# Hand-managed ring of eight PSUM banks, with scores batched per half-slice and attention steps rescheduled

A Trainium2 kernel in Tile, reviewed for correctness before it was run.

## The reference

~~~python
import numpy as np
import jax
import jax.numpy as jnp
def _softmax(x, axis=-1):
    return jax.nn.softmax(x, axis=axis)
def _gelu(x):
    return jax.nn.gelu(x, approximate=True)
def _silu(x):
    return jax.nn.silu(x)
def _sigmoid(x):
    return jax.nn.sigmoid(x)
def _layernorm(x, axis=-1, eps=1e-5):
    m = jnp.mean(x, axis=axis, keepdims=True)
    v = jnp.var(x, axis=axis, keepdims=True)
    return (x - m) / jnp.sqrt(v + eps)
def _scatter_add(tgt, idx, src, axis=0):
    return tgt.at[idx].add(src)
def _segment_sum(src, seg, n):
    return jax.ops.segment_sum(src, seg, n)
kernel_name = 'mk_adj_preln_d1_adj_768_0c56ca'
def setup_inputs(seed: int = 0):
    np.random.seed(seed)
    _w = jnp.asarray
    def _rec_inputs():
        import jax
        import jax.numpy as jnp
        _gk = jax.random.key(seed)
        x = -0.0001538 + 1 * jax.random.normal(jax.random.fold_in(_gk, 1), (128, 128, 768), jnp.float32)
        _a = jax.random.bernoulli(jax.random.fold_in(_gk, 2), 0.125, (128, 128, 128))
        _af = _a.astype(jnp.float32)
        _af = _af * jax.random.uniform(jax.random.fold_in(_gk, 3), (128, 128, 128), jnp.float32, 0.05, 0.999992)
        adj = _af
        return x, adj
    x, adj = _rec_inputs()
    def _L0_gnn_setup():
        import jax, jax.numpy as jnp
        import numpy as np
        B, N, D, H = (8, 1024, 768, 12)
        HD = D // H
        def _split_heads(x):
            b, n, _ = x.shape
            return x.reshape(b, n, H, HD).transpose(0, 2, 1, 3)
        key = jax.random.key(seed)
        ks = jax.random.split(key, 10)
        input_graph = jax.random.normal(ks[0], (B, N, D), dtype=jnp.float32)
        u = jax.random.uniform(ks[1], (B, N, N), dtype=jnp.float32)
        keep = jax.random.uniform(ks[2], (B, N, N)) < 0.15
        adj = jnp.where(keep, u, 0.0)
        s = 1.0 / np.sqrt(D)
        Wq = jax.random.normal(ks[3], (D, D), dtype=jnp.float32) * s
        bq = jnp.zeros((D,), dtype=jnp.float32)
        Wk = jax.random.normal(ks[4], (D, D), dtype=jnp.float32) * s
        bk = jnp.zeros((D,), dtype=jnp.float32)
        Wv = jax.random.normal(ks[5], (D, D), dtype=jnp.float32) * s
        bv = jnp.zeros((D,), dtype=jnp.float32)
        beta = jnp.asarray(0.1, dtype=jnp.float32)
        return {'input_graph': input_graph, 'adj': adj, 'Wq': Wq, 'bq': bq, 'Wk': Wk, 'bk': bk, 'Wv': Wv, 'bv': bv, 'beta': beta}
    _L0_gnn_all = _L0_gnn_setup()
    _L0_gnn_in = {k: v for k, v in _L0_gnn_all.items() if k in ('Wq', 'bq', 'Wk', 'bk', 'Wv', 'bv', 'beta', )}
    del _L0_gnn_all
    return {
        "x": x,
        "adj": adj,
        "L0_gnn_Wq": _L0_gnn_in["Wq"],
        "L0_gnn_bq": _L0_gnn_in["bq"],
        "L0_gnn_Wk": _L0_gnn_in["Wk"],
        "L0_gnn_bk": _L0_gnn_in["bk"],
        "L0_gnn_Wv": _L0_gnn_in["Wv"],
        "L0_gnn_bv": _L0_gnn_in["bv"],
        "L0_gnn_beta": _L0_gnn_in["beta"],
    }
def reference(x, adj, L0_gnn_Wq, L0_gnn_bq, L0_gnn_Wk, L0_gnn_bk, L0_gnn_Wv, L0_gnn_bv, L0_gnn_beta):
    import jax
    import jax.numpy as jnp
    def _L0_gnn_ref(input_graph, adj, Wq, bq, Wk, bk, Wv, bv, beta):
        import jax, jax.numpy as jnp
        import numpy as np
        B, N, D, H = (8, 1024, 768, 12)
        HD = D // H
        def _split_heads(x):
            b, n, _ = x.shape
            return x.reshape(b, n, H, HD).transpose(0, 2, 1, 3)
        q = _split_heads(input_graph @ Wq + bq)
        k = _split_heads(input_graph @ Wk + bk)
        v = _split_heads(input_graph @ Wv + bv)
        scores = jnp.einsum('bhqd,bhkd->bhqk', q, k) / jnp.sqrt(jnp.asarray(HD, input_graph.dtype))
        adj_e = adj[:, None, :, :]
        scores = scores + beta * adj_e
        scores = jnp.where(adj_e > 0, scores, jnp.asarray(-9000000000000000.0, scores.dtype))
        probs = jax.nn.softmax(scores, axis=-1)
        out = jnp.einsum('bhqk,bhkd->bhqd', probs, v)
        return out.transpose(0, 2, 1, 3).reshape(input_graph.shape[0], input_graph.shape[1], D)
    h = jnp.maximum(_layernorm(x, axis=-1), 0.0)
    x = x + _L0_gnn_ref(h, adj, L0_gnn_Wq, L0_gnn_bq, L0_gnn_Wk, L0_gnn_bk, L0_gnn_Wv, L0_gnn_bv, L0_gnn_beta)
    return x
~~~

## The kernel before

This version passed the check below.

~~~python
import math
from contextlib import ExitStack
import concourse.bass as bass
import concourse.tile as tile
from concourse import mybir
from concourse.masks import make_identity
from concourse._compat import with_exitstack
F32 = mybir.dt.float32
I32 = mybir.dt.int32
U8 = mybir.dt.uint8
AF = mybir.ActivationFunctionType
ALU = mybir.AluOpType
AX = mybir.AxisListType
P = 128
HEADS = 12
GRP = 4
EPS = 1e-5
MASKED = -9000000000000000.0
SCORE_CAP = 60.0
BIAS_CAP = 20.0
SUM_CAP = 1e15
TINY = 1e-30
@with_exitstack
def kernel_body(
    ctx: ExitStack,
    tc: tile.TileContext,
    x: bass.AP,
    adj: bass.AP,
    wq: bass.AP,
    bq: bass.AP,
    wk: bass.AP,
    bk: bass.AP,
    wv: bass.AP,
    bv: bass.AP,
    beta: bass.AP,
    out: bass.AP,
):
    nc = tc.nc
    keep = ctx.enter_context(tc.tile_pool(name="keep", bufs=1))
    bad = keep.tile([1, 1], I32, name="bad")
    args = (x, adj, wq, bq, wk, bk, wv, bv, beta, out)
    direct(tc, *args, bad)
    again = nc.values_load(bad[0:1, 0:1])
    with tc.If(again > 0):
        general(tc, *args)
PRODUCTS = (
    ("S9", "T9", "c", (((1, 1), -1),)),
    ("A10", "T12", "a", (((1, 0), -1),)),
    ("S10", "T10", "b", (((1, 0), 1),)),
    ("S2", "T2", "c", (((0, 1), -1),)),
    ("S8", "B12", "d", (((1, 1), -1), ((1, 2), 1))),
    ("S6", "T6", "a", (((0, 0), -1),)),
    ("S3", "B01", "c", (((0, 2), -1),)),
    ("S7", "T7", "b", (((0, 0), 1),)),
    ("A12", "T4", "d", (((1, 0), -1),)),
    ("S14", "B21", "c", (((0, 1), 1),)),
    ("S0", "T0", "a", (((0, 2), 1),)),
    ("A01", "T13", "b", (((0, 1), 1),)),
    ("A02", "T1", "c", (((0, 0), 1),)),
    ("S5", "B22", "a", (((1, 2), 1),)),
    ("S11", "T11", "b", (((1, 1), 1),)),
)
SUMS_A = (
    ("S9", "A01", "A10", 1), ("S10", "A11", "A12", 1), ("S2", "A10", "A00", -1), ("S8", "A10", "A11", 1),
    ("S6", "S2", "A02", 1), ("S3", "A00", "A01", 1), ("S7", "A01", "S10", -1), ("S14", "S7", "A02", 1),
    ("S0", "A00", "A02", -1), ("S5", "A12", "S6", -1), ("S11", "A11", "A01", -1),
)
SUMS_B = (
    ("T9", "-B01", "B12", -1), ("T2", "B01", "B02", 1), ("T2", "T2", "B22", 1), ("T10", "B10", "B12", 1),
    ("T0", "B00", "B02", 1), ("T12", "-B00", "B12", -1), ("T6", "T0", "B22", 1), ("T7", "T10", "B21", -1),
    ("T1", "T6", "B20", 1), ("T1", "T1", "B21", -1), ("T4", "T10", "B20", -1), ("T11", "B11", "B12", 1),
    ("T11", "T11", "B21", -1), ("T13", "B11", "B01", -1), ("T13", "T13", "T10", -1),
)
HOME = {"B00": "T12", "B10": "T10", "B02": "T0", "B20": "T4", "B11": "T13"}
SLICES = ("qk0", "v", "qk1")
LAST = (0, 1, 2, 3, 5, 7, 6, 10, 11, 9, 4, 12, 8, 13, 14)
HT_AT = {"A01": 0, "A00": 1, "A11": 2, "A02": 3, "A10": 4, "A12": 9}
SUMS_AT = (5, 9, 6, 6, 7, 8, 9, 10, 11, 13, 14)
@with_exitstack
def direct(ctx, tc, x, adj, wq, bq, wk, bk, wv, bv, beta, out, bad):
    nc = tc.nc
    B, N, D = x.shape
    HD = D // HEADS
    NC = D // P
    NG = B // GRP
    W = GRP * N
    H2 = W // 2
    VH = D // 2
    VE = HD + 1
    ISCALE = math.sqrt(HD)
    SQ = 32
    NB = P // SQ
    QD = D // NB
    assert N == P and 2 * HD == P and B % GRP == 0 and W == 512 and NC == 6 and GRP == 4
    const = ctx.enter_context(tc.tile_pool(name="const", bufs=1))
    work = ctx.enter_context(tc.tile_pool(name="work", bufs=4))
    stat = ctx.enter_context(tc.tile_pool(name="stat", bufs=4))
    psum = ctx.enter_context(tc.tile_pool(name="psum", bufs=4, space=bass.MemoryType.PSUM))
    xg, A, biasT, vt, qk = {}, {}, {}, {}, {}
    def load_x(G, g, engines):
        t = xg[G, g] = work.tile([P, NB, QD], F32, tag="x", name=f"x_{G}_{g}")
        src = x[G * GRP + g].rearrange("(b i) (a f) -> a i b f", i=SQ, a=NB)
        for a in range(NB):
            engines[a % len(engines)].dma_start(t[a * SQ:(a + 1) * SQ], src[a])
    for g in range(GRP):
        load_x(0, g, (nc.sync, nc.scalar))
    ident = const.tile([P, P], F32, name="ident")
    make_identity(nc, ident)
    fold = const.tile([P, SQ], F32, name="fold")
    nc.vector.tensor_reduce(fold, ident.rearrange("p (a i) -> p i a", i=SQ), AX.X, ALU.add)
    mean8 = const.tile([P, NB, SQ], F32, name="mean8")
    made = nc.vector.tensor_scalar(mean8, fold[:, None, :].to_broadcast([P, NB, SQ]), -0.125, None, op0=ALU.mult)
    nhalf = const.tile([P, 1], F32, name="nhalf")
    nc.gpsimd.memset(nhalf, -0.5)
    ones = const.tile([P, 1], F32, name="ones")
    nc.gpsimd.memset(ones, 1.0)
    seen = const.tile([P, 2, 2 * GRP], F32, name="seen")
    nc.gpsimd.memset(seen, 0.0)
    seen_b = const.tile([P, GRP], F32, name="seen_b")
    nc.gpsimd.memset(seen_b, 0.0)
    vring = [const.tile([P, 2 * GRP, VE], F32, name=f"v{i}") for i in range(7)]
    for v in vring:
        nc.gpsimd.memset(v[:, :, HD:VE], 1.0)
    nv = [0]
    wt = {}
    def load_block(sl, k, j, t):
        def part(w, at, n):
            return w.rearrange("(p c) n -> p c n", c=NC)[:, 2 * k:2 * k + 2, at:at + n]
        if sl == "v":
            nc.sync.dma_start(t, part(wv, j * 2 * P, 2 * P))
        else:
            oc = j + 3 * int(sl[2])
            for i, w in enumerate((wq, wk)):
                nc.sync.dma_start(t[:, :, i * P:(i + 1) * P], part(w, oc * P, P))
    def load_weights(sl):
        for b in [f"B{k}{j}" for j in range(3) for k in range(3)]:
            t = const.tile([P, 2, H2], F32, name=f"{sl}_{HOME.get(b, b)}")
            load_block(sl, int(b[1]), int(b[2]), t)
            wt[sl, b] = t
    def sum_weights(sl, n):
        name, a, b, sign = SUMS_B[n]
        if (sl, name) not in wt:
            raw = [r for r, home in HOME.items() if home == name]
            wt[sl, name] = wt[sl, raw[0]] if raw else const.tile([P, 2, H2], F32, name=f"{sl}_{name}")
        if a[0] == "-":
            nc.vector.scalar_tensor_tensor(wt[sl, name], wt[sl, a[1:]], -1.0, wt[sl, b], op0=ALU.mult,
                                           op1=ALU.add if sign > 0 else ALU.subtract)
        else:
            nc.vector.tensor_tensor(wt[sl, name], wt[sl, a], wt[sl, b], ALU.add if sign > 0 else ALU.subtract)
    load_weights("qk0")
    beta_c = const.tile([P, 1], F32, name="beta_c")
    nc.scalar.dma_start(beta_c, beta[None, :].to_broadcast([P, 1]))
    nc.gpsimd.tensor_scalar(beta_c, beta_c, ISCALE, None, op0=ALU.mult)
    bqk = const.tile([P, 2, NC], F32, name="bqk")
    with nc.allow_non_contiguous_dma(reason="two biases of one row each"):
        nc.scalar.dma_start(bqk[:, 0, :], bq.rearrange("(c p) -> p c", p=P))
        nc.scalar.dma_start(bqk[:, 1, :], bk.rearrange("(c p) -> p c", p=P))
    bv_b = const.tile([P, D], F32, name="bv_b")
    st, pm, rstd, shift = {}, {}, {}, {}
    def stats(G, g):
        if G not in st:
            st[G] = stat.tile([P, GRP * NB, nc.vector.BN_STATS_DIM], F32, tag="st", name=f"st_{G}", bufs=2)
        for b in range(NB):
            nc.vector.bn_stats(st[G][:, g * NB + b, :], xg[G, g][:, b, :])
    def halves(G, lo, hi, n):
        return st[G].rearrange("p b (h m) -> p b h m", h=2)[:, lo:hi, :, n]
    def moments_1(G, lo, hi):
        n = hi - lo
        pm[G, lo] = psum.tile([P, 2, n, 2], F32, tag="at", name=f"pm_{G}_{lo}")
        for q in range(0, P, HD):
            nc.tensor.matmul(pm[G, lo][q:q + HD, 0], mean8.rearrange("p a i -> p (a i)")[:, q:q + HD],
                             halves(G, lo, hi, 1), start=True, stop=True)
        mean = stat.tile([P, n], F32, tag="mean", name=f"mean_{G}_{lo}", bufs=2)
        nc.vector.tensor_reduce(mean, pm[G, lo][:, 0], AX.X, ALU.add)
        d = stat.tile([P, n, 2], F32, tag="dev", name=f"dev_{G}_{lo}", bufs=2)
        nc.vector.tensor_tensor(d, halves(G, lo, hi, 1), mean[:, :, None].to_broadcast([P, n, 2]), ALU.add)
        nc.vector.tensor_tensor(d, d, d, ALU.mult)
        nc.vector.scalar_tensor_tensor(d, halves(G, lo, hi, 2), 2.0 / QD, d, op0=ALU.mult, op1=ALU.add)
        return mean, d
    squares = {}
    def moments_2(G, lo, hi, mean, d):
        n = hi - lo
        for q in range(0, P, HD):
            squares[0] = nc.tensor.matmul(pm[G, lo][q:q + HD, 1], mean8.rearrange("p a i -> p (a i)")[:, q:q + HD],
                                          d, start=True, stop=True)
        ve = stat.tile([P, n], F32, tag="ve", name=f"ve_{G}_{lo}", bufs=2)
        nc.vector.tensor_reduce(ve, pm[G, lo][:, 1], AX.X, ALU.add)
        nc.vector.tensor_scalar(ve, ve, -1.0, EPS, op0=ALU.mult, op1=ALU.add)
        r = stat.tile([P, n], F32, tag="rstd", name=f"rstd_{G}_{lo}", bufs=2)
        nc.gpsimd.tensor_tensor(r, ve, nhalf.to_broadcast([P, n]), ALU.pow)
        t = stat.tile([P, n], F32, tag="shift", name=f"shift_{G}_{lo}", bufs=2)
        shifted = nc.gpsimd.tensor_tensor(t, mean, r, ALU.mult)
        for b in range(lo, hi):
            rstd[G, b], shift[G, b] = r[:, b - lo:b - lo + 1], t[:, b - lo:b - lo + 1]
        return shifted
    def norm(G, g):
        for b in range(NB):
            t = xg[G, g][:, b, :]
            n = g * NB + b
            nc.scalar.activation(t, t, AF.Relu, bias=shift[G, n], scale=rstd[G, n])
    def to_hT(G, r, k):
        name = f"A{r}{k}"
        t = A[G, name] = work.tile([P, 2, H2], F32, tag=name, name=f"{name}_{G}", bufs=1 + (name in ("A01", "A02")))
        for g in range(2):
            src = xg[G, 2 * r + g].rearrange("p b (j c) -> p c b j", c=NC)[:, 2 * k:2 * k + 2]
            last = nc.vector.transpose(t[:, :, g * N:(g + 1) * N].rearrange("p c (b i) -> p c b i", i=SQ), src)
        return last
    def sum_acts(G, n):
        name, a, b, sign = SUMS_A[n]
        t = work.tile([P, 2, H2], F32, tag=name, name=f"{name}_{G}", bufs=1)
        nc.vector.tensor_tensor(t, A[G, a], A[G, b], ALU.add if sign > 0 else ALU.subtract)
        A[G, name] = t
    def load_adj(G):
        t = work.tile([P, GRP, NB, SQ], F32, tag="adj", name=f"adj_{G}", bufs=1)
        src = adj[G * GRP:(G + 1) * GRP].rearrange("g (b i) (a j) -> a i (g b) j", i=SQ, a=NB)
        for a in range(NB):
            nc.sync.dma_start(t[a * SQ:(a + 1) * SQ].rearrange("p g b j -> p (g b) j"), src[a])
        return t
    def bias_1(G, raw):
        a = work.tile([P, GRP, N], F32, tag="adjT", name=f"adjT_{G}", bufs=1)
        nc.vector.transpose(a, raw.rearrange("p g b j -> p g (b j)"))
        kp = work.tile([P, GRP, N], U8, tag="kp", name=f"kp_{G}", bufs=1)
        nc.vector.tensor_scalar(kp, a, 0.0, None, op0=ALU.is_gt)
        nc.vector.tensor_scalar(a, a, beta_c, BIAS_CAP * ISCALE, op0=ALU.mult, op1=ALU.min)
        t = biasT[G] = work.tile([P, GRP, N], F32, tag="biasT", name=f"biasT_{G}", bufs=2)
        nc.gpsimd.memset(t, MASKED)
        nc.vector.copy_predicated(t, kp, a)
        nc.scalar.activation(a, a, AF.Square)
        return a
    def bias_2(G, a):
        bm = stat.tile([P, GRP], F32, tag="bm", name=f"bm_{G}", bufs=1)
        nc.vector.tensor_reduce(bm, a, AX.X, ALU.max)
        nc.vector.tensor_tensor(seen_b, seen_b, bm, ALU.max)
    banks, added = {}, {}
    def product(G, sl, n):
        an, bn, chain, uses = PRODUCTS[n]
        first = all(p[2] != chain for p in PRODUCTS[:n])
        if first:
            banks[chain] = psum.tile([P, 2, H2], F32, tag="mm", name=f"p{chain}_{G}_{sl}")
        p = banks[chain]
        a, b = A[G, an], wt[sl, bn]
        for i in range(2):
            for c in range(2):
                if sl == "v":
                    lhs, rhs = a[:, c, i * N:(i + 1) * N], b[:, c, :]
                else:
                    lhs, rhs = b[:, c, i * P:(i + 1) * P], a[:, c, :]
                for q in range(0, P, HD):
                    nc.tensor.matmul(p[q:q + HD, i, :], lhs[:, q:q + HD], rhs, start=(first and i == 0 and c == 0),
                                     stop=(c == 1), skip_group_check=True)
        for (r, j), sign in uses:
            key = (G, sl, r, j)
            if sl == "v":
                got = p.rearrange("p g (h d) -> p (g h) d", d=HD)
                if key not in vt:
                    vt[key] = vring[nv[0] % len(vring)]
                    nv[0] += 1
                    o4 = vt[key].rearrange("p (g h) e -> p g h e", g=2)[:, :, :, 0:HD]
                    bias = bv_b[:, j * 2 * P:(j + 1) * 2 * P].rearrange("p (h d) -> p h d", d=HD)
                    added[G] = nc.vector.tensor_tensor(o4, bias[:, None, :, :].to_broadcast([P, 2, 4, HD]),
                                                        p.rearrange("p g (h d) -> p g h d", d=HD),
                                                        ALU.add if sign > 0 else ALU.subtract)
                else:
                    o = vt[key][:, :, 0:HD]
                    added[G] = nc.vector.tensor_tensor(o, o, got, ALU.add if sign > 0 else ALU.subtract)
            elif key not in qk:
                t = qk[key] = work.tile([P, 2, H2], F32, tag="qk", name=f"{sl}_{G}_{r}_{j}", bufs=10)
                oc = j + 3 * int(sl[2])
                for i in range(2):
                    nc.scalar.activation(t[:, i, :], p[:, i, :], AF.Identity, bias=bqk[:, i, oc:oc + 1],
                                         scale=float(sign))
            else:
                t = qk[key]
                added[G] = nc.vector.tensor_tensor(t, t, p, ALU.add if sign > 0 else ALU.subtract)
    es, xo = {}, {}
    def scores(G, oc):
        u, j = oc // 3, oc % 3
        t = xo[G, oc] = work.tile([P, GRP, P], F32, tag="xo", name=f"xo_{G}_{oc}", bufs=3)
        nc.sync.dma_start(t, x[G * GRP:(G + 1) * GRP, :, oc * P:(oc + 1) * P].rearrange("g n d -> n g d"))
        ps = [psum.tile([P, GRP, N], F32, tag="at", name=f"sc_{G}_{oc}_{i}") for i in range(2)]
        for g in range(GRP):
            t = qk[G, f"qk{u}", g // 2, j]
            at = slice((g % 2) * N, (g % 2 + 1) * N)
            for i in range(2):
                r = slice(i * HD, (i + 1) * HD)
                for k in range(0, N, HD):
                    nc.tensor.matmul(ps[i][k:k + HD, g, :], t[r, 1, at][:, k:k + HD], t[r, 0, at],
                                     start=True, stop=True)
        for i in range(2):
            e = es[G, oc, i] = work.tile([P, GRP, N], F32, tag="e", name=f"e_{G}_{oc}_{i}")
            nc.vector.scalar_tensor_tensor(e, ps[i], SCORE_CAP * ISCALE, biasT[G], op0=ALU.min, op1=ALU.add)
            nc.scalar.activation(e, e, AF.Exp, scale=1.0 / ISCALE)
    def weigh(G, oc, r, pa, o):
        sm = stat.tile([P, 4, 1], F32, tag="sm", name=f"sm_{G}_{oc}_{r}")
        nc.vector.tensor_scalar(sm, pa[:, :, HD:VE], TINY, None, op0=ALU.max)
        rs = stat.tile([P, 4, 1], F32, tag="rs", name=f"rs_{G}_{oc}_{r}")
        nc.vector.reciprocal(rs, sm)
        nc.vector.tensor_mul(o, pa[:, :, 0:HD], rs.to_broadcast([P, 4, HD]))
        for i, t in enumerate((sm, rs)):
            s = seen[:, i, 4 * r:4 * r + 4]
            nc.vector.tensor_tensor(s, s, t.rearrange("p b e -> p (b e)"), ALU.max)
    def attend(G, oc):
        o = work.tile([P, 2, 4, HD], F32, tag="o", name=f"o_{G}_{oc}", bufs=2)
        for r in range(2):
            pa = psum.tile([P, 4, VE], F32, tag="at", name=f"av_{G}_{oc}_{r}")
            for g in range(2):
                for i in range(2):
                    h = 2 * oc + i
                    for q in range(0, P, HD):
                        nc.tensor.matmul(pa[q:q + HD, 2 * g + i, :], es[G, oc, i][:, 2 * r + g, q:q + HD],
                                         vt[G, "v", r, h // 4][:, 4 * g + h % 4, :], start=True, stop=True)
            weigh(G, oc, r, pa, o[:, r])
        t = xo[G, oc]
        nc.gpsimd.tensor_add(t, t, o.rearrange("p a (b j) d -> p (a b) (j d)", j=2))
        nc.sync.dma_start(out[G * GRP:(G + 1) * GRP, :, oc * P:(oc + 1) * P].rearrange("g n d -> n g d"), t)
    def scores_half(G, oc, r):
        u, j = oc // 3, oc % 3
        g0 = G * GRP + 2 * r
        t = xo[G, oc, r] = work.tile([P, 2, P], F32, tag="xo", name=f"xo_{G}_{oc}_{r}", bufs=3)
        nc.sync.dma_start(t, x[g0:g0 + 2, :, oc * P:(oc + 1) * P].rearrange("g n d -> n g d"))
        ps = [psum.tile([P, 2, N], F32, tag="at", name=f"sc_{G}_{oc}_{r}_{i}") for i in range(2)]
        t = qk[G, f"qk{u}", r, j]
        for g in range(2):
            for i in range(2):
                h = slice(i * HD, (i + 1) * HD)
                for k in range(0, N, HD):
                    nc.tensor.matmul(ps[i][k:k + HD, g, :], t[h, 1, g * N + k:g * N + k + HD],
                                     t[h, 0, g * N:(g + 1) * N], start=True, stop=True)
        e = es[G, oc, r] = work.tile([P, 2, 2, N], F32, tag="e", name=f"e_{G}_{oc}_{r}")
        for i in range(2):
            nc.vector.scalar_tensor_tensor(e[:, i], ps[i], SCORE_CAP * ISCALE, biasT[G][:, 2 * r:2 * r + 2, :],
                                           op0=ALU.min, op1=ALU.add)
            nc.scalar.activation(e[:, i], e[:, i], AF.Exp, scale=1.0 / ISCALE)
    def attend_half(G, oc, r):
        o = work.tile([P, 4, HD], F32, tag="o", name=f"o_{G}_{oc}_{r}", bufs=2)
        pa = psum.tile([P, 4, VE], F32, tag="at", name=f"av_{G}_{oc}_{r}")
        for g in range(2):
            for i in range(2):
                h = 2 * oc + i
                for q in range(0, P, HD):
                    nc.tensor.matmul(pa[q:q + HD, 2 * g + i, :], es[G, oc, r][:, i, g, q:q + HD],
                                     vt[G, "v", r, h // 4][:, 4 * g + h % 4, :], start=True, stop=True)
        weigh(G, oc, r, pa, o)
        t = xo[G, oc, r]
        nc.vector.tensor_add(t, t, o.rearrange("p (b j) d -> p b (j d)", j=2))
        g0 = G * GRP + 2 * r
        nc.sync.dma_start(out[g0:g0 + 2, :, oc * P:(oc + 1) * P].rearrange("g n d -> n g d"), t)
    def attention(G, u):
        todo = {}
        for i in range(3):
            todo.setdefault(1 + 4 * i, []).append(lambda oc=3 * u + i: scores(G, oc))
            todo.setdefault(5 + 4 * i, []).insert(0, lambda oc=3 * u + i: attend(G, oc))
        return todo
    def slice_of(G, sl, todo, order=range(len(PRODUCTS))):
        for at, n in enumerate(order):
            product(G, sl, n)
            for f in todo.get(at, ()):
                f()
    def plain_slice(G, sl, todo):
        n = 0
        for r in range(2):
            for j in range(3):
                p = psum.tile([P, 2, H2], F32, tag="mm", name=f"plain_{G}_{r}_{j}")
                for k in range(3):
                    a, b = A[G, f"A{r}{k}"], wt[sl, f"B{k}{j}"]
                    for i in range(2):
                        for c in range(2):
                            nc.tensor.matmul(p[:, i, :], b[:, c, i * P:(i + 1) * P], a[:, c, :],
                                             start=(k == 0 and i == 0 and c == 0), stop=(c == 1),
                                             skip_group_check=True)
                    if k == 2:
                        t = qk[G, sl, r, j] = work.tile([P, 2, H2], F32, tag="qk", name=f"{sl}_{G}_{r}_{j}", bufs=10)
                        oc = j + 3 * int(sl[2])
                        for i in range(2):
                            nc.scalar.activation(t[:, i, :], p[:, i, :], AF.Identity, bias=bqk[:, i, oc:oc + 1])
                    for f in todo.get(n, ()):
                        f()
                    n += 1
    adj_0 = load_adj(0)
    nc.sync.dma_start(bv_b, bv[None, :].to_broadcast([P, D]))
    load_weights("v")
    PARTS = (((0, NB), (NB, 2 * NB)), ((2 * NB, 4 * NB),))
    first = {}
    def half(r, step):
        for lo, hi in PARTS[r]:
            graphs = range(lo // NB, hi // NB)
            if step == 0:
                for g in graphs:
                    stats(0, g)
            elif step == 1:
                first[lo] = moments_1(0, lo, hi)
            else:
                first["pool"] = moments_2(0, lo, hi, *first[lo])
                for g in graphs:
                    norm(0, g)
        if step == 2:
            for k in range(3):
                first["dve"] = to_hT(0, r, k)
    def after(f, *args):
        with tc.issue_after(first["dve"].ins), tc.issue_after(first["pool"].ins):
            return f(*args)
    with tc.issue_after(made.ins):
        for step in range(3):
            half(0, step)
    with tc.issue_after(squares[0].ins):
        warm = psum.tile([P, P], F32, tag="mm", name="warm")
        for n in range(10):
            nc.tensor.matmul(warm, ident, ident, start=True, stop=True)
    def behind_adds(f, *args):
        with tc.issue_after(added[0].ins):
            return f(*args)
    for G in range(NG):
        todo = attention(G - 1, 1) if G else {}
        def then(n, f):
            todo.setdefault(n, []).append(f)
        if G + 1 < NG:
            for g in range(GRP):
                then(6, lambda g=g: load_x(G + 1, g, (nc.sync,)))
                if G:
                    then(11 + g, lambda g=g: stats(G + 1, g))
        if not G:
            load_weights("qk1")
            with tc.issue_after(first["dve"].ins):
                half(1, 0)
            then(1, lambda: half(1, 1))
            then(2, lambda: half(1, 2))
            for n in range(len(SUMS_A)):
                then(n + 5, lambda n=n: after(sum_acts, 0, n))
            for n in range(len(SUMS_B)):
                then(n // 2 + 5, lambda n=n: after(sum_weights, "v", n))
            plain_slice(0, "qk0", todo)
        else:
            if G == 1:
                for n in range(8, len(SUMS_B)):
                    then(n - 8, lambda n=n: sum_weights("qk0", n))
            slice_of(G, "qk0", todo)
        todo = {}
        if G + 1 < NG:
            got = []
            at = 1 if G else 6
            for g in range(GRP):
                if not G:
                    then(g, lambda g=g: stats(G + 1, g))
                then(at + 5 + g, lambda g=g: norm(G + 1, g))
            then(at, lambda: got.extend(moments_1(G + 1, 0, GRP * NB)))
            then(at + 2, lambda: moments_2(G + 1, 0, GRP * NB, *got[:2]))
            if G:
                then(8, lambda: got.append(bias_1(G + 1, load_adj(G + 1))))
                then(12, lambda: bias_2(G + 1, got[2]))
            else:
                for n in range(len(SUMS_B)):
                    then(n, lambda n=n: behind_adds(sum_weights, "qk1", n))
                then(10, lambda: bias_2(0, behind_adds(bias_1, 0, adj_0)))
        slice_of(G, "v", todo)
        todo = attention(G, 0)
        def transposes(n):
            with tc.issue_after(added[G].ins):
                to_hT(G + 1, int(n[1]), int(n[2]))
        if not G:
            for n in range(8):
                then(n, lambda n=n: behind_adds(sum_weights, "qk0", n))
            then(13, lambda: bias_2(1, behind_adds(bias_1, 1, load_adj(1))))
        if G + 1 < NG:
            for n, at in HT_AT.items():
                then(at, lambda n=n: transposes(n))
            for n, at in enumerate(SUMS_AT):
                then(at, lambda n=n: sum_acts(G + 1, n))
        if G + 1 < NG:
            slice_of(G, "qk1", todo)
            continue
        todo = {}
        for at, f, *args in (
            (0, scores, 0), (3, attend, 0), (3, scores, 1), (6, attend, 1), (6, scores, 2), (9, attend, 2),
            (9, scores_half, 5, 0), (10, scores_half, 4, 0), (11, attend_half, 5, 0), (12, scores_half, 3, 0),
            (12, attend_half, 4, 0), (13, scores_half, 3, 1), (13, attend_half, 3, 0), (14, scores_half, 5, 1),
            (14, attend_half, 3, 1), (14, scores_half, 4, 1), (14, attend_half, 5, 1), (14, attend_half, 4, 1),
        ):
            then(at, lambda f=f, args=args: f(G, *args))
        slice_of(G, "qk1", todo, LAST)
    worst = stat.tile([P, 3], F32, tag="worst", name="worst", bufs=1)
    nc.vector.tensor_reduce(worst[:, 0:2], seen, AX.X, ALU.max)
    nc.vector.tensor_reduce(worst[:, 2:3], seen_b, AX.X, ALU.max)
    over = stat.tile([P, 3], F32, tag="over", name="over", bufs=1)
    nc.vector.tensor_scalar(over[:, 0:2], worst[:, 0:2], SUM_CAP, None, op0=ALU.is_gt)
    nc.vector.tensor_scalar(over[:, 2:3], worst[:, 2:3], (BIAS_CAP * ISCALE) ** 2, None, op0=ALU.is_ge)
    pf = psum.tile([P, 4], F32, tag="mm", name="pf")
    nc.tensor.matmul(pf[0:1, 0:3], ones, over, start=True, stop=True)
    n_bad = stat.tile([1, 1], F32, tag="nbad", name="nbad", bufs=1)
    nc.vector.tensor_reduce(n_bad, pf[0:1, 0:3], AX.X, ALU.max)
    nc.vector.tensor_copy(bad, n_bad)
@with_exitstack
def general(ctx, tc, x, adj, wq, bq, wk, bk, wv, bv, beta, out):
    nc = tc.nc
    B, N, D = x.shape
    HD = D // HEADS
    NC = D // P
    VH = D // 2
    SCALE = 1.0 / math.sqrt(HD)
    const = ctx.enter_context(tc.tile_pool(name="gconst", bufs=1))
    work = ctx.enter_context(tc.tile_pool(name="gwork", bufs=2))
    psum = ctx.enter_context(tc.tile_pool(name="gpsum", bufs=1, space=bass.MemoryType.PSUM))
    ident = const.tile([P, P], F32, name="g_ident")
    make_identity(nc, ident)
    nhalf = const.tile([P, 1], F32, name="g_nhalf")
    nc.gpsimd.memset(nhalf, -0.5)
    beta_c = const.tile([P, 1], F32, name="g_beta")
    nc.sync.dma_start(beta_c, beta[None, :].to_broadcast([P, 1]))
    bq_c = const.tile([P, NC], F32, name="g_bq")
    bk_c = const.tile([P, NC], F32, name="g_bk")
    with nc.allow_non_contiguous_dma(reason="two biases of one row each"):
        nc.sync.dma_start(bq_c, bq.rearrange("(c p) -> p c", p=P))
        nc.sync.dma_start(bk_c, bk.rearrange("(c p) -> p c", p=P))
    bv_b = const.tile([P, D], F32, name="g_bv")
    nc.sync.dma_start(bv_b, bv[None, :].to_broadcast([P, D]))
    w_sb = {}
    for name, src in (("wq", wq), ("wk", wk), ("wv", wv)):
        w_sb[name] = const.tile([P, NC, D], F32, name=f"g_{name}")
        nc.sync.dma_start(w_sb[name], src.rearrange("(c p) d -> p c d", p=P))
    with tc.For_i(0, B, 1) as b:
        xg = work.tile([P, D], F32, tag="x", name="g_x")
        nc.sync.dma_start(xg, x[bass.ds(b, 1)].rearrange("b n d -> (b n) d"))
        a = work.tile([P, N], F32, tag="a", name="g_a")
        nc.sync.dma_start(a, adj[bass.ds(b, 1)].rearrange("b q k -> (b q) k"))
        bias = work.tile([P, N], F32, tag="bias", name="g_bias")
        nc.vector.tensor_scalar(bias, a, beta_c, None, op0=ALU.mult)
        kp = work.tile([P, N], U8, tag="kp", name="g_kp")
        nc.vector.tensor_scalar(kp, a, 0.0, None, op0=ALU.is_gt)
        st = work.tile([P, 2, nc.vector.BN_STATS_DIM], F32, tag="st", name="g_st")
        for s in range(2):
            nc.vector.bn_stats(st[:, s, :], xg[:, s * VH:(s + 1) * VH])
        mv = work.tile([P, nc.vector.BN_AGGR_DIM], F32, tag="mv", name="g_mv")
        nc.vector.bn_aggr(mv, st)
        ve = work.tile([P, 1], F32, tag="ve", name="g_ve")
        nc.vector.tensor_scalar(ve, mv[:, 1:2], EPS, None, op0=ALU.add)
        rstd = work.tile([P, 1], F32, tag="rstd", name="g_rstd")
        nc.gpsimd.tensor_tensor(rstd, ve, nhalf, ALU.pow)
        xn = work.tile([P, D], F32, tag="xn", name="g_xn")
        nc.vector.tensor_scalar(xn, xg, mv[:, 0:1], rstd, op0=ALU.subtract, op1=ALU.mult)
        hT = work.tile([P, NC, N], F32, tag="hT", name="g_hT")
        for c in range(NC):
            pt = psum.tile([P, N], F32, tag="pt", name=f"g_pt{c}")
            nc.tensor.transpose(pt, xn[:, c * P:(c + 1) * P], ident)
            nc.scalar.activation(hT[:, c, :], pt, AF.Relu)
        v = work.tile([P, D], F32, tag="v", name="g_v")
        for s in range(2):
            pv = psum.tile([P, VH], F32, tag="pv", name=f"g_pv{s}")
            for c in range(NC):
                nc.tensor.matmul(pv, hT[:, c, :], w_sb["wv"][:, c, s * VH:(s + 1) * VH],
                                 start=(c == 0), stop=(c == NC - 1))
            nc.vector.tensor_add(v[:, s * VH:(s + 1) * VH], pv, bv_b[:, s * VH:(s + 1) * VH])
        for oc in range(NC):
            pq = psum.tile([P, N], F32, tag="pq", name=f"g_pq{oc}")
            pk = psum.tile([P, N], F32, tag="pk", name=f"g_pk{oc}")
            for p, name in ((pq, "wq"), (pk, "wk")):
                for c in range(NC):
                    nc.tensor.matmul(p, w_sb[name][:, c, oc * P:(oc + 1) * P], hT[:, c, :],
                                     start=(c == 0), stop=(c == NC - 1))
            qT = work.tile([P, N], F32, tag="q", name=f"g_q{oc}")
            kT = work.tile([P, N], F32, tag="k", name=f"g_k{oc}")
            nc.vector.tensor_scalar(qT, pq, bq_c[:, oc:oc + 1], SCALE, op0=ALU.add, op1=ALU.mult)
            nc.scalar.activation(kT, pk, AF.Identity, bias=bk_c[:, oc:oc + 1])
            for j in range(2):
                r = slice(j * HD, (j + 1) * HD)
                h = 2 * oc + j
                sc = psum.tile([P, N], F32, tag="sc", name=f"g_sc{h}")
                nc.tensor.matmul(sc, qT[r, :], kT[r, :], start=True, stop=True)
                t = work.tile([P, N], F32, tag="t", name=f"g_t{h}")
                nc.gpsimd.memset(t, MASKED)
                nc.vector.tensor_add(sc, sc, bias)
                nc.vector.copy_predicated(t, kp, sc)
                nmax = work.tile([P, 1], F32, tag="nmax", name=f"g_nmax{h}")
                nc.vector.tensor_reduce(nmax, t, AX.X, ALU.max, negate=True)
                sm = work.tile([P, 1], F32, tag="sm", name=f"g_sm{h}")
                nc.scalar.activation(t, t, AF.Exp, bias=nmax, accum_out=sm)
                rs = work.tile([P, 1], F32, tag="rs", name=f"g_rs{h}")
                nc.vector.reciprocal(rs, sm)
                pp = psum.tile([P, N], F32, tag="pp", name=f"g_pp{h}")
                nc.tensor.transpose(pp, t, ident)
                pT = work.tile([P, N], F32, tag="pT", name=f"g_pT{h}")
                nc.scalar.copy(pT, pp)
                pa = psum.tile([P, HD], F32, tag="pa", name=f"g_pa{h}")
                nc.tensor.matmul(pa, pT, v[:, h * HD:(h + 1) * HD], start=True, stop=True)
                nc.vector.scalar_tensor_tensor(xg[:, h * HD:(h + 1) * HD], pa, rs, xg[:, h * HD:(h + 1) * HD],
                                               op0=ALU.mult, op1=ALU.add)
        nc.sync.dma_start(out[bass.ds(b, 1)].rearrange("b n d -> (b n) d"), xg)
_INS = ['x', 'adj', 'L0_gnn_Wq', 'L0_gnn_bq', 'L0_gnn_Wk', 'L0_gnn_bk', 'L0_gnn_Wv', 'L0_gnn_bv', 'L0_gnn_beta']
_OUTS = [((128, 128, 768), 'float32')]
def kernel(**inputs):
    import numpy as _np
    import concourse.bacc as _bacc
    import concourse.tile as _tile
    from concourse import mybir as _mybir
    from concourse.bass_utils import run_bass_kernel_spmd as _run
    nc = _bacc.Bacc("TRN2", target_bir_lowering=False, num_devices=1)
    arrays, args = {}, []
    for name in _INS:
        a = _np.ascontiguousarray(inputs[name])
        a = a.reshape(a.shape or (1,))
        arrays[f"in_{name}_dram"] = a
        args.append(nc.dram_tensor(f"in_{name}_dram", a.shape, _mybir.dt.from_np(a.dtype), kind="ExternalInput").ap())
    for i, (shape, dtype) in enumerate(_OUTS):
        dt = _mybir.dt.from_np(_np.dtype(dtype))
        args.append(nc.dram_tensor(f"out_{i}_dram", shape, dt, kind="ExternalOutput").ap())
    with _tile.TileContext(nc) as tc:
        kernel_body(tc, *args)
    r = _run(nc, [arrays], core_ids=[0])
    got = tuple(r.results[0][f"out_{i}_dram"] for i in range(len(_OUTS)))
    return got[0]
~~~

## The change

The change replaces the two four-deep PSUM tags by eight persistent bank tiles that are passed round through `take` and `give`, so any stage can use any free bank. `scores` now handles three head pairs at once in six banks, earlier than before: in the `v` slice for the first half of the heads (for group 0, in its `qk1` slice), and early in the next `qk0` slice for the second. The residual loads of `scores` move to `load_xo`, in `attention` three products ahead of each `attend`. The `e` ring grows to six and the `qk` ring shrinks to eight, so the SBUF footprint stays level.

~~~diff
--- before.py
+++ after.py
@@ -1,5 +1,6 @@
 import math
+from collections import deque
 from contextlib import ExitStack
 import concourse.bass as bass
 import concourse.tile as tile
 from concourse import mybir
@@ -72,8 +73,10 @@
     ("T11", "T11", "B21", -1), ("T13", "B11", "B01", -1), ("T13", "T13", "T10", -1),
 )
 HOME = {"B00": "T12", "B10": "T10", "B02": "T0", "B20": "T4", "B11": "T13"}
 SLICES = ("qk0", "v", "qk1")
+SC_AT = 1
+AV_AT = (5, 8, 11)
 LAST = (0, 1, 2, 3, 5, 7, 6, 10, 11, 9, 4, 12, 8, 13, 14)
 HT_AT = {"A01": 0, "A00": 1, "A11": 2, "A02": 3, "A10": 4, "A12": 9}
 SUMS_AT = (5, 9, 6, 6, 7, 8, 9, 10, 11, 13, 14)
 @with_exitstack
@@ -94,9 +97,11 @@
     assert N == P and 2 * HD == P and B % GRP == 0 and W == 512 and NC == 6 and GRP == 4
     const = ctx.enter_context(tc.tile_pool(name="const", bufs=1))
     work = ctx.enter_context(tc.tile_pool(name="work", bufs=4))
     stat = ctx.enter_context(tc.tile_pool(name="stat", bufs=4))
-    psum = ctx.enter_context(tc.tile_pool(name="psum", bufs=4, space=bass.MemoryType.PSUM))
+    psum = ctx.enter_context(tc.tile_pool(name="psum", bufs=1, space=bass.MemoryType.PSUM))
+    free = deque(psum.tile([P, W], F32, name=f"bank{i}") for i in range(8))
+    take, give = free.popleft, free.append
     xg, A, biasT, vt, qk = {}, {}, {}, {}, {}
     def load_x(G, g, engines):
         t = xg[G, g] = work.tile([P, NB, QD], F32, tag="x", name=f"x_{G}_{g}")
         src = x[G * GRP + g].rearrange("(b i) (a f) -> a i b f", i=SQ, a=NB)
@@ -165,9 +170,10 @@
     def halves(G, lo, hi, n):
         return st[G].rearrange("p b (h m) -> p b h m", h=2)[:, lo:hi, :, n]
     def moments_1(G, lo, hi):
         n = hi - lo
-        pm[G, lo] = psum.tile([P, 2, n, 2], F32, tag="at", name=f"pm_{G}_{lo}")
+        bank = pm[G, lo, "bank"] = take()
+        pm[G, lo] = bank[:, 0:4 * n].rearrange("p (s b h) -> p s b h", s=2, h=2)
         for q in range(0, P, HD):
             nc.tensor.matmul(pm[G, lo][q:q + HD, 0], mean8.rearrange("p a i -> p (a i)")[:, q:q + HD],
                              halves(G, lo, hi, 1), start=True, stop=True)
         mean = stat.tile([P, n], F32, tag="mean", name=f"mean_{G}_{lo}", bufs=2)
@@ -184,8 +190,9 @@
             squares[0] = nc.tensor.matmul(pm[G, lo][q:q + HD, 1], mean8.rearrange("p a i -> p (a i)")[:, q:q + HD],
                                           d, start=True, stop=True)
         ve = stat.tile([P, n], F32, tag="ve", name=f"ve_{G}_{lo}", bufs=2)
         nc.vector.tensor_reduce(ve, pm[G, lo][:, 1], AX.X, ALU.add)
+        give(pm[G, lo, "bank"])
         nc.vector.tensor_scalar(ve, ve, -1.0, EPS, op0=ALU.mult, op1=ALU.add)
         r = stat.tile([P, n], F32, tag="rstd", name=f"rstd_{G}_{lo}", bufs=2)
         nc.gpsimd.tensor_tensor(r, ve, nhalf.to_broadcast([P, n]), ALU.pow)
         t = stat.tile([P, n], F32, tag="shift", name=f"shift_{G}_{lo}", bufs=2)
@@ -231,14 +238,15 @@
         bm = stat.tile([P, GRP], F32, tag="bm", name=f"bm_{G}", bufs=1)
         nc.vector.tensor_reduce(bm, a, AX.X, ALU.max)
         nc.vector.tensor_tensor(seen_b, seen_b, bm, ALU.max)
     banks, added = {}, {}
-    def product(G, sl, n):
+    def product(G, sl, n, order):
         an, bn, chain, uses = PRODUCTS[n]
-        first = all(p[2] != chain for p in PRODUCTS[:n])
+        mine = [i for i in order if PRODUCTS[i][2] == chain]
+        first = n == mine[0]
         if first:
-            banks[chain] = psum.tile([P, 2, H2], F32, tag="mm", name=f"p{chain}_{G}_{sl}")
-        p = banks[chain]
+            banks[chain] = take()
+        p = banks[chain].rearrange("p (i w) -> p i w", i=2)
         a, b = A[G, an], wt[sl, bn]
         for i in range(2):
             for c in range(2):
                 if sl == "v":
@@ -263,34 +271,40 @@
                 else:
                     o = vt[key][:, :, 0:HD]
                     added[G] = nc.vector.tensor_tensor(o, o, got, ALU.add if sign > 0 else ALU.subtract)
             elif key not in qk:
-                t = qk[key] = work.tile([P, 2, H2], F32, tag="qk", name=f"{sl}_{G}_{r}_{j}", bufs=10)
+                t = qk[key] = work.tile([P, 2, H2], F32, tag="qk", name=f"{sl}_{G}_{r}_{j}", bufs=8)
                 oc = j + 3 * int(sl[2])
                 for i in range(2):
                     nc.scalar.activation(t[:, i, :], p[:, i, :], AF.Identity, bias=bqk[:, i, oc:oc + 1],
                                          scale=float(sign))
             else:
                 t = qk[key]
                 added[G] = nc.vector.tensor_tensor(t, t, p, ALU.add if sign > 0 else ALU.subtract)
+        if n == mine[-1]:
+            give(banks.pop(chain))
     es, xo = {}, {}
-    def scores(G, oc):
-        u, j = oc // 3, oc % 3
+    def load_xo(G, oc):
         t = xo[G, oc] = work.tile([P, GRP, P], F32, tag="xo", name=f"xo_{G}_{oc}", bufs=3)
         nc.sync.dma_start(t, x[G * GRP:(G + 1) * GRP, :, oc * P:(oc + 1) * P].rearrange("g n d -> n g d"))
-        ps = [psum.tile([P, GRP, N], F32, tag="at", name=f"sc_{G}_{oc}_{i}") for i in range(2)]
-        for g in range(GRP):
-            t = qk[G, f"qk{u}", g // 2, j]
-            at = slice((g % 2) * N, (g % 2 + 1) * N)
+    def scores(G, u):
+        order = (3 * u, 3 * u + 2, 3 * u + 1)
+        ps = {(oc, i): take() for oc in order for i in range(2)}
+        for oc in order:
+            for g in range(GRP):
+                t = qk[G, f"qk{u}", g // 2, oc % 3]
+                at = slice((g % 2) * N, (g % 2 + 1) * N)
+                for i in range(2):
+                    r = slice(i * HD, (i + 1) * HD)
+                    for k in range(0, N, HD):
+                        nc.tensor.matmul(ps[oc, i][k:k + HD, g * N:(g + 1) * N], t[r, 1, at][:, k:k + HD], t[r, 0, at],
+                                         start=True, stop=True)
             for i in range(2):
-                r = slice(i * HD, (i + 1) * HD)
-                for k in range(0, N, HD):
-                    nc.tensor.matmul(ps[i][k:k + HD, g, :], t[r, 1, at][:, k:k + HD], t[r, 0, at],
-                                     start=True, stop=True)
-        for i in range(2):
-            e = es[G, oc, i] = work.tile([P, GRP, N], F32, tag="e", name=f"e_{G}_{oc}_{i}")
-            nc.vector.scalar_tensor_tensor(e, ps[i], SCORE_CAP * ISCALE, biasT[G], op0=ALU.min, op1=ALU.add)
-            nc.scalar.activation(e, e, AF.Exp, scale=1.0 / ISCALE)
+                e = es[G, oc, i] = work.tile([P, GRP, N], F32, tag="e", name=f"e_{G}_{oc}_{i}", bufs=6)
+                nc.vector.scalar_tensor_tensor(e, ps[oc, i].rearrange("p (g n) -> p g n", g=GRP), SCORE_CAP * ISCALE,
+                                               biasT[G], op0=ALU.min, op1=ALU.add)
+                give(ps[oc, i])
+                nc.scalar.activation(e, e, AF.Exp, scale=1.0 / ISCALE)
     def weigh(G, oc, r, pa, o):
         sm = stat.tile([P, 4, 1], F32, tag="sm", name=f"sm_{G}_{oc}_{r}")
         nc.vector.tensor_scalar(sm, pa[:, :, HD:VE], TINY, None, op0=ALU.max)
         rs = stat.tile([P, 4, 1], F32, tag="rs", name=f"rs_{G}_{oc}_{r}")
@@ -301,79 +315,86 @@
             nc.vector.tensor_tensor(s, s, t.rearrange("p b e -> p (b e)"), ALU.max)
     def attend(G, oc):
         o = work.tile([P, 2, 4, HD], F32, tag="o", name=f"o_{G}_{oc}", bufs=2)
         for r in range(2):
-            pa = psum.tile([P, 4, VE], F32, tag="at", name=f"av_{G}_{oc}_{r}")
+            bank = take()
+            pa = bank[:, 0:4 * VE].rearrange("p (b e) -> p b e", e=VE)
             for g in range(2):
                 for i in range(2):
                     h = 2 * oc + i
                     for q in range(0, P, HD):
                         nc.tensor.matmul(pa[q:q + HD, 2 * g + i, :], es[G, oc, i][:, 2 * r + g, q:q + HD],
                                          vt[G, "v", r, h // 4][:, 4 * g + h % 4, :], start=True, stop=True)
             weigh(G, oc, r, pa, o[:, r])
+            give(bank)
         t = xo[G, oc]
         nc.gpsimd.tensor_add(t, t, o.rearrange("p a (b j) d -> p (a b) (j d)", j=2))
         nc.sync.dma_start(out[G * GRP:(G + 1) * GRP, :, oc * P:(oc + 1) * P].rearrange("g n d -> n g d"), t)
     def scores_half(G, oc, r):
         u, j = oc // 3, oc % 3
         g0 = G * GRP + 2 * r
         t = xo[G, oc, r] = work.tile([P, 2, P], F32, tag="xo", name=f"xo_{G}_{oc}_{r}", bufs=3)
         nc.sync.dma_start(t, x[g0:g0 + 2, :, oc * P:(oc + 1) * P].rearrange("g n d -> n g d"))
-        ps = [psum.tile([P, 2, N], F32, tag="at", name=f"sc_{G}_{oc}_{r}_{i}") for i in range(2)]
+        ps = [take() for i in range(2)]
         t = qk[G, f"qk{u}", r, j]
         for g in range(2):
             for i in range(2):
                 h = slice(i * HD, (i + 1) * HD)
                 for k in range(0, N, HD):
-                    nc.tensor.matmul(ps[i][k:k + HD, g, :], t[h, 1, g * N + k:g * N + k + HD],
+                    nc.tensor.matmul(ps[i][k:k + HD, g * N:(g + 1) * N], t[h, 1, g * N + k:g * N + k + HD],
                                      t[h, 0, g * N:(g + 1) * N], start=True, stop=True)
-        e = es[G, oc, r] = work.tile([P, 2, 2, N], F32, tag="e", name=f"e_{G}_{oc}_{r}")
+        e = es[G, oc, r] = work.tile([P, 2, 2, N], F32, tag="e", name=f"e_{G}_{oc}_{r}", bufs=6)
         for i in range(2):
-            nc.vector.scalar_tensor_tensor(e[:, i], ps[i], SCORE_CAP * ISCALE, biasT[G][:, 2 * r:2 * r + 2, :],
+            nc.vector.scalar_tensor_tensor(e[:, i], ps[i][:, 0:2 * N].rearrange("p (g n) -> p g n", g=2), SCORE_CAP * ISCALE, biasT[G][:, 2 * r:2 * r + 2, :],
                                            op0=ALU.min, op1=ALU.add)
+            give(ps[i])
             nc.scalar.activation(e[:, i], e[:, i], AF.Exp, scale=1.0 / ISCALE)
     def attend_half(G, oc, r):
         o = work.tile([P, 4, HD], F32, tag="o", name=f"o_{G}_{oc}_{r}", bufs=2)
-        pa = psum.tile([P, 4, VE], F32, tag="at", name=f"av_{G}_{oc}_{r}")
+        bank = take()
+        pa = bank[:, 0:4 * VE].rearrange("p (b e) -> p b e", e=VE)
         for g in range(2):
             for i in range(2):
                 h = 2 * oc + i
                 for q in range(0, P, HD):
                     nc.tensor.matmul(pa[q:q + HD, 2 * g + i, :], es[G, oc, r][:, i, g, q:q + HD],
                                      vt[G, "v", r, h // 4][:, 4 * g + h % 4, :], start=True, stop=True)
         weigh(G, oc, r, pa, o)
+        give(bank)
         t = xo[G, oc, r]
         nc.vector.tensor_add(t, t, o.rearrange("p (b j) d -> p b (j d)", j=2))
         g0 = G * GRP + 2 * r
         nc.sync.dma_start(out[g0:g0 + 2, :, oc * P:(oc + 1) * P].rearrange("g n d -> n g d"), t)
     def attention(G, u):
         todo = {}
-        for i in range(3):
-            todo.setdefault(1 + 4 * i, []).append(lambda oc=3 * u + i: scores(G, oc))
-            todo.setdefault(5 + 4 * i, []).insert(0, lambda oc=3 * u + i: attend(G, oc))
+        for i, oc in enumerate((3 * u, 3 * u + 2, 3 * u + 1)):
+            todo[AV_AT[i] - 3] = [lambda oc=oc: load_xo(G, oc)]
+            todo.setdefault(AV_AT[i], []).append(lambda oc=oc: attend(G, oc))
         return todo
     def slice_of(G, sl, todo, order=range(len(PRODUCTS))):
         for at, n in enumerate(order):
-            product(G, sl, n)
+            product(G, sl, n, order)
             for f in todo.get(at, ()):
                 f()
     def plain_slice(G, sl, todo):
         n = 0
         for r in range(2):
             for j in range(3):
-                p = psum.tile([P, 2, H2], F32, tag="mm", name=f"plain_{G}_{r}_{j}")
+                bank = take()
+                p = bank.rearrange("p (i w) -> p i w", i=2)
                 for k in range(3):
                     a, b = A[G, f"A{r}{k}"], wt[sl, f"B{k}{j}"]
                     for i in range(2):
                         for c in range(2):
                             nc.tensor.matmul(p[:, i, :], b[:, c, i * P:(i + 1) * P], a[:, c, :],
                                              start=(k == 0 and i == 0 and c == 0), stop=(c == 1),
                                              skip_group_check=True)
                     if k == 2:
-                        t = qk[G, sl, r, j] = work.tile([P, 2, H2], F32, tag="qk", name=f"{sl}_{G}_{r}_{j}", bufs=10)
+                        t = qk[G, sl, r, j] = work.tile([P, 2, H2], F32, tag="qk", name=f"{sl}_{G}_{r}_{j}", bufs=8)
                         oc = j + 3 * int(sl[2])
                         for i in range(2):
                             nc.scalar.activation(t[:, i, :], p[:, i, :], AF.Identity, bias=bqk[:, i, oc:oc + 1])
+                        give(bank)
                     for f in todo.get(n, ()):
                         f()
                     n += 1
     adj_0 = load_adj(0)
@@ -402,18 +423,21 @@
     with tc.issue_after(made.ins):
         for step in range(3):
             half(0, step)
     with tc.issue_after(squares[0].ins):
-        warm = psum.tile([P, P], F32, tag="mm", name="warm")
+        warm = take()
         for n in range(10):
-            nc.tensor.matmul(warm, ident, ident, start=True, stop=True)
+            nc.tensor.matmul(warm[:, 0:P], ident, ident, start=True, stop=True)
+        give(warm)
     def behind_adds(f, *args):
         with tc.issue_after(added[0].ins):
             return f(*args)
     for G in range(NG):
         todo = attention(G - 1, 1) if G else {}
         def then(n, f):
             todo.setdefault(n, []).append(f)
+        if G:
+            todo.setdefault(SC_AT, []).insert(0, lambda: scores(G - 1, 1))
         if G + 1 < NG:
             for g in range(GRP):
                 then(6, lambda g=g: load_x(G + 1, g, (nc.sync,)))
                 if G:
@@ -433,9 +457,9 @@
             if G == 1:
                 for n in range(8, len(SUMS_B)):
                     then(n - 8, lambda n=n: sum_weights("qk0", n))
             slice_of(G, "qk0", todo)
-        todo = {}
+        todo = {SC_AT: [lambda: scores(G, 0)]} if G else {}
         if G + 1 < NG:
             got = []
             at = 1 if G else 6
             for g in range(GRP):
@@ -452,8 +476,10 @@
                     then(n, lambda n=n: behind_adds(sum_weights, "qk1", n))
                 then(10, lambda: bias_2(0, behind_adds(bias_1, 0, adj_0)))
         slice_of(G, "v", todo)
         todo = attention(G, 0)
+        if not G:
+            todo.setdefault(SC_AT, []).insert(0, lambda: scores(0, 0))
         def transposes(n):
             with tc.issue_after(added[G].ins):
                 to_hT(G + 1, int(n[1]), int(n[2]))
         if not G:
@@ -469,9 +495,9 @@
             slice_of(G, "qk1", todo)
             continue
         todo = {}
         for at, f, *args in (
-            (0, scores, 0), (3, attend, 0), (3, scores, 1), (6, attend, 1), (6, scores, 2), (9, attend, 2),
+            (0, load_xo, 0), (0, load_xo, 1), (0, load_xo, 2), (0, attend, 0), (2, attend, 2), (4, attend, 1),
             (9, scores_half, 5, 0), (10, scores_half, 4, 0), (11, attend_half, 5, 0), (12, scores_half, 3, 0),
             (12, attend_half, 4, 0), (13, scores_half, 3, 1), (13, attend_half, 3, 0), (14, scores_half, 5, 1),
             (14, attend_half, 3, 1), (14, scores_half, 4, 1), (14, attend_half, 5, 1), (14, attend_half, 4, 1),
         ):
@@ -482,9 +508,9 @@
     nc.vector.tensor_reduce(worst[:, 2:3], seen_b, AX.X, ALU.max)
     over = stat.tile([P, 3], F32, tag="over", name="over", bufs=1)
     nc.vector.tensor_scalar(over[:, 0:2], worst[:, 0:2], SUM_CAP, None, op0=ALU.is_gt)
     nc.vector.tensor_scalar(over[:, 2:3], worst[:, 2:3], (BIAS_CAP * ISCALE) ** 2, None, op0=ALU.is_ge)
-    pf = psum.tile([P, 4], F32, tag="mm", name="pf")
+    pf = take()
     nc.tensor.matmul(pf[0:1, 0:3], ones, over, start=True, stop=True)
     n_bad = stat.tile([1, 1], F32, tag="nbad", name="nbad", bufs=1)
     nc.vector.tensor_reduce(n_bad, pf[0:1, 0:3], AX.X, ALU.max)
     nc.vector.tensor_copy(bad, n_bad)
~~~

## The check

The check is the build for the chip, then a run in the instruction-level simulator with its race detector on. The run must end, and the outputs must be finite and agree with the reference within bounds. The ways it can end:

A. it passes
B. a data race: two accesses to the same memory (SBUF, PSUM or DRAM) that nothing orders, a PSUM bank conflict among them
C. a semaphore race: a wait that different increments can meet, or an increment or clear that is not ordered with a wait and can change what the wait sees
D. deadlock or hang: instructions wait on each other for ever, whether the build finds the cycle, the simulator stops, or the run times out
E. NaN or inf turns up in an output or on the way
F. wrong values: finite, but they differ from the reference by more than the check allows
G. a read of memory that was never written or still holds another tile's data, or an access out of bounds
H. the build refuses the kernel: no space, an operand or instruction that the hardware rules do not allow, or a check of the builder such as low-precision accumulation
I. the chip stops the program with an error

## The review, before the run

**Least trusted place: the schedule dictionary in `attention`.** `AV_AT = (5, 8, 11)`, and the load is entered three steps ahead by plain assignment: `todo[AV_AT[i] - 3] = [lambda oc=oc: load_xo(G, oc)]`. The trips for u=0 visit oc = 0, 2, 1:
- i=0: `todo[2] = [load_xo 0]`, `todo[5] = [attend 0]`.
- i=1: 8-3 = 5, so `todo[5] = [load_xo 2]` replaces the list that held `attend 0`. `todo[8] = [attend 2]`.
- i=2: 11-3 = 8, so `todo[8] = [load_xo 1]` replaces `attend 2`. `todo[11] = [attend 1]`.

Only the middle head pair (oc 1, or oc 4 for u=1) is ever attended. The version before used `setdefault` on both entries and kept everything.

`attend` holds the only output DMA for its column block. For G = 0..30 both halves come from `attention`, so blocks 0, 2, 3 and 5 of graphs 0..123 are never stored. The last group is spared, because it uses its explicit list and `scores_half`/`attend_half`.

The fallback does not repair this. `seen` starts at 0 and collects finite sums from the remaining attends. `over` should therefore stay 0, `again > 0` is false, and `general` does not run.

Two thirds of the columns of 124 graphs keep whatever the output buffer held. The simulator fills unwritten memory with NaN, so the finite check should trip. If the harness zeroes outputs first, the same fault shows as wrong values.

**Would something stop it earlier?**
- Bank count: at `SC_AT = 1` chains c and a hold two banks and `scores` takes six, which is exactly eight. In the `v` slice `moments_1` is appended after `scores`, when six banks are back. Later peaks are four chains plus one or two. `popleft` never meets an empty deque.
- Chain closing: `mine[-1]` returns each bank, and every slice ends with all eight free. `LAST` keeps each chain's internal order, so `first` is unchanged.
- Bank reuse: banks are persistent tiles with distinct names, so Tile sees every write-after-read. `give` is only trace-time bookkeeping and follows the last read in each case.
- Written bits: each bank is a full 2 KiB. The Trainium skill's PSUM page says a first matmul clears the whole bank over the quadrants it writes. The i=1 half therefore overwrites, as before. Other matmuls do not accumulate.
- `qk` with 8 slots: six old tiles plus the two made by products 0 and 1 exist when `scores` is traced. Product 2 reuses key (1,0), and product 3 needs a slot only after the readers are traced. No cycle.
- `e` with 6 slots: one batch fills it, and the previous batch's accessors are all traced earlier. Tiles left unread by the lost attends are still released after their writers.
- `xo` with 3 slots: unread loads are released after their DMA.
- `biasT` with 2 slots: `biasT[G]` is made in the preceding group (G=0 in its own `v` slice), before the earlier `scores`. The new tile at step 8 follows `scores(G-1, 1)`.
- SBUF: `e` grows by two 2 KiB tiles and `qk` drops two, for no net change.
- PSUM in `general`: the pool of `direct` closes first, and seven banks follow.
- Shapes: `4 * n`, `4 * VE = 260` and `2 * N` all fit 512 columns, and the rearranged views match the old tiles.
- Numerics of the blocks that are stored are unchanged.

Nothing found stops the build or the simulation before outputs are inspected.

Chances: A 2%, B 2%, C 1%, D 3%, E 60%, F 24%, G 5%, H 2%, I 1%.

Forecast: E

## The result

The version produced NaN or inf.

~~~text
output 0 (128, 128, 768): relative error nan (under 2e-2 is asked for); farthest at (0, 0, 0): nan for -2.8153374195098877; 8126464 of 12582912 elements are not finite
~~~

## The repair

A later version passed the same check. Against the failing version:

~~~diff
--- before.py
+++ after.py
@@ -367,7 +367,7 @@
     def attention(G, u):
         todo = {}
         for i, oc in enumerate((3 * u, 3 * u + 2, 3 * u + 1)):
-            todo[AV_AT[i] - 3] = [lambda oc=oc: load_xo(G, oc)]
+            todo.setdefault(AV_AT[i] - 3, []).append(lambda oc=oc: load_xo(G, oc))
             todo.setdefault(AV_AT[i], []).append(lambda oc=oc: attend(G, oc))
         return todo
     def slice_of(G, sl, todo, order=range(len(PRODUCTS))):
~~~

## Why

**The fault.** In `attention` the loads of the residual are entered by plain assignment: `todo[AV_AT[i] - 3] = [lambda oc=oc: load_xo(G, oc)]`. The attend steps are entered with `setdefault(...).append(...)`. `AV_AT = (5, 8, 11)` has a spacing of 3, and the load leads its attend by 3. Each load after the first therefore falls on the key of the attend before it.

For u=0 the loop visits oc 0, 2, 1:

- i=0 sets key 2 to load 0 and key 5 to attend 0.
- i=1 sets key 5 to load 2, which discards attend 0, and key 8 to attend 2.
- i=2 sets key 8 to load 1, which discards attend 2, and key 11 to attend 1.

Three loads and one attend remain. For u=1 the survivor is oc 4.

`attend` ends with the only store that `direct` makes of its block, `nc.sync.dma_start(out[G * GRP:(G + 1) * GRP, :, oc * P:(oc + 1) * P]...`. So blocks 0, 2, 3 and 5 are never stored for a group whose two halves come from `attention`. Those are groups 0 to 30. The last group discards the result of `attention(G, 0)` for an explicit list, and finishes its second half with `attend_half`.

**The arithmetic.** 31 groups of 4 graphs are 124 graphs. Each lacks 4 blocks of 128 columns on 128 rows: 124 × 128 × 512 = 8126464. The tool reports "8126464 of 12582912 elements are not finite", the same number. Its farthest point, (0, 0, 0), lies in graph 0, block 0. Memory that was never written holds NaN in the simulator, so the lost stores show as NaN.

`general` would have stored every graph whole. The NaN that remains is what results when `again > 0` is false: the guard watches softmax sums and biases, and does not see a missing store.

**The repair.** One line changes, to `todo.setdefault(AV_AT[i] - 3, []).append(lambda oc=oc: load_xo(G, oc))`. Key 5 then holds attend 0 followed by load 2, and key 8 holds attend 2 followed by load 1. All three attends and their stores are emitted again. This cures the fault: the missing work comes back, and no check is loosened.

The bank ring with `take` and `give`, the batched `scores`, the `e` ring of 6, the `qk` ring of 8 and `SC_AT` are all untouched by the repair, and the later version passed with them. They have nothing to do with the failure.

**Not settled.** The message gives a count and one position, not a map of the NaN, so the block-by-block pattern is inferred from the code. The exact count leaves little room for another reading. A lead or spacing that avoids the shared keys should also help (not run).

## On a chip

Yes, it would do harm: the store instructions are never emitted, so on a chip those blocks of `out` would keep whatever the DRAM buffer held, and those values would not be the kernel's results, whether or not they were NaN. This rests on the code; what a fresh output buffer holds on a chip is not shown.

## The review in hindsight

The forecast was right, and so was the cause. The deciding step was to expand the dictionary key by key: "8-3 = 5, so `todo[5] = [load_xo 2]` replaces the list that held `attend 0`". The review then asked what depended on the lost closure, found that `attend` holds the only output DMA for its block, and checked that the fallback would not run.

It also saw that the last group escapes through its own list, which is why the damage stops at 124 graphs. That reading gives the tool's count exactly: 124 × 128 rows × 512 columns is 8126464. The review stopped at "Two thirds of the columns of 124 graphs" and did not multiply it out, though nothing was lost by that.

The 24 percent left on wrong values depended on how output memory starts out. The simulator's NaN fill, which the review itself cited, already favoured E. The checks of banks, `qk`, `e` and `xo` are consistent with the later version, which kept those parts and passed.

## What to carry to other kernels

When a kernel's schedule is built in a dictionary of lists, expand every key with its real numbers and look for two writers of one key; a plain assignment drops whatever was there. Take special care when a lead equals the spacing between steps, as 3 and 3 did here. Then count the output stores against the blocks of the output: here the dropped steps raised no build error, and the fallback guard, which watches only computed values, did not notice them.
